# A change to a kernel

A Trainium2 kernel in raw Bass. Each change is traced through the code before it is run; then its result is given, and at the end why.

## The inputs

The reference program's inputs, by name, type and shape:

~~~text
x: float32 [4, 512, 512]
ctx_2048: float32 [4, 512, 512]
L0_ffn_attn_norm_w: float32 [512]
L0_ffn_q_w: float32 [2048, 512]
L0_ffn_k_w: float32 [512, 512]
L0_ffn_v_w: float32 [512, 512]
L0_ffn_o_w: float32 [512, 2048]
L0_ffn_q_norm_w: float32 [128]
L0_ffn_k_norm_w: float32 [128]
L0_ffn_ffn_norm_w: float32 [512]
L0_ffn_gate_w: float32 [8, 512]
L0_ffn_wg: float32 [8, 352, 512]
L0_ffn_wu: float32 [8, 352, 512]
L0_ffn_wd: float32 [8, 512, 352]
~~~

## The kernel

This version passes the check below. Parts that the changes do not touch are left out, as marked.

~~~python
import concourse.bass as bass
from concourse import mybir
from contextlib import ExitStack
F32 = mybir.dt.float32
F32R = mybir.dt.float32r
BF16 = mybir.dt.bfloat16
U32 = mybir.dt.uint32
I32 = mybir.dt.int32
ALU = mybir.AluOpType
ACT = mybir.ActivationFunctionType
AX = mybir.AxisListType
B, S, D = 4, 512, 512
P = 128
NT = B * S // P
TT = S // P
KC = D // P
HD = 128
HQ, HKV = 16, 4
G = HQ // HKV
E, I = 8, 352
# ... lines 21 to 29 left out
ROW = D + 3
RMS, W1, W2 = D, D + 1, D + 2
class Steps:
    def __init__(self, engine, sem, base=0):
        self.engine, self.sem, self.base, self.n = engine, sem, base, 0
    def done(self, ins):
        self.n += 1
        ins.then_inc(self.sem, 1)
    def wait(self):
        self.engine.wait_ge(self.sem, self.base + self.n)
    def chain(self, ins):
        self.done(ins)
        self.wait()
def rsqrt(nc, chain, out, x, t, u):
    chain(nc.vector.tensor_scalar(u.bitcast(U32), x.bitcast(U32), 1, None, ALU.logical_shift_right))
    chain(nc.vector.tensor_scalar(out.bitcast(I32), u.bitcast(I32), -1.0, RSQRT_MAGIC, ALU.mult, ALU.add))
# ... lines 46 to 49 left out
def build(nc, x, ctxT, w_attn, wqkvo, qn, kn, cos, sin, w_ffn, gate, wexp, ident_d, mask_d, dispf_d, disph_d, out):
    with ExitStack() as ctx:
        ident = ctx.enter_context(nc.sbuf_tensor("ident", [P, P], F32))
        logits = ctx.enter_context(nc.sbuf_tensor("logits", [P, NT, E], F32))
        wx_dram = nc.dram_tensor("wx_scratch", (E, 2, P, ECOLS), F32, kind="Internal").ap()
        row_dram = nc.dram_tensor("row_scratch", (B * S, ROW), F32, kind="Internal").ap()
        wcolf, extra = ctx.enter_context(nc.sbuf_tensor("wcolf", [P, KC], F32)), ctx.enter_context(nc.sbuf_tensor("extra", [P, NT, 3], F32))
        last_acc = ctx.enter_context(nc.sbuf_tensor("last_acc", [P, TT, D], F32))
# ... lines 58 to 61 left out
        ecum = ctx.enter_context(nc.sbuf_tensor("ecum", [P, E], I32))
        gu_in, dn_in = ([ctx.enter_context(nc.semaphore(f"{n}{i}")) for i in range(RING_WE)] for n in ("gu_in", "dn_in"))
        def load_expert(sp, e, down):
            for a in range(2):
                at = (e % RING_WE * 2 + a) * ECOLS
                if down:
                    sp.dma_start(we[:, at + KC * GU:at + ECOLS].bitcast(F32), wx_dram[e, a, :, KC * GU:ECOLS]).then_inc(dn_in[e % RING_WE], 16)
                else:
                    sp.dma_start(we[:, at:at + KC * GU].bitcast(F32), wx_dram[e, a, :, 0:KC * GU]).then_inc(gu_in[e % RING_WE], 16)
        idg, ids, eoff, eneed = (ctx.enter_context(nc.sbuf_tensor(n, [P, NTP], I32)) for n in ("idg", "ids", "eoff", "eneed"))
        first, second = (ctx.enter_context(nc.sbuf_tensor(n, [P, NTP], F32)) for n in ("first", "second"))
        xg = [ctx.enter_context(nc.sbuf_tensor(f"xg{i}", [P, ROW], F32)) for i in range(NG)]
        x_in = [ctx.enter_context(nc.semaphore(f"xg_in{i}")) for i in range(NG)]
        moe(nc, dispf_d, disph_d, load_expert, we, gu_in, dn_in, ident, logits, idg, ids, first, second, eoff, eneed, ecum, extra, xg, x_in, last_acc,
# ... lines 76 to 134 left out
ECOLS = KC * GU + IC * D
PIECES = [(k * GU + u * I, I, k) for k in range(KC) for u in range(2)] + [(KC * GU + n * IP, IP, None) for n in range(IC * D // IP)]
NPIECE = E * len(PIECES)
RING_E = 2
NIT = B * HKV
# ... lines 140 to 143 left out
RAW = ([("q", j, c) for j in range(3) for c in range(6)] + [("o", 0, c) for c in range(G)] + [("q", 3, c) for c in range(6)]
# ... lines 145 to 148 left out
def need(engine, sem, count):
    if count > 0:
        engine.wait_ge(sem, count)
def units(it, h, place):
    b, g = divmod(it, HKV)
    slot = (h, place)
    if b + 1 < B:
# ... lines 156 to 158 left out
    for kind, i in FILL.get(slot, ()):
        if (kind != "o" or it) and (it + 1 < NIT or kind in "ou"):
            yield kind, i
    if b + 1 < B:
# ... lines 163 to 173 left out
def mixer(nc, x, ctxT, w_attn, wqkvo, wexp, wx_dram, qn, kn, cos, sin, w_ffn, gate_d, ident_d, mask_d, ident, logits, wcolf, extra, last_acc,
          x2_saved, hid_added, row_dram, out):
    with ExitStack() as ctx:
        def sb(name, shape, dt=F32):
            return ctx.enter_context(nc.sbuf_tensor(name, shape, dt))
        def sem(name):
            return ctx.enter_context(nc.semaphore(name))
# ... lines 181 to 185 left out
        QS = [S - j * P for j in range(TT)]
        PT_AT = [sum(QS[:j]) for j in range(TT)]
        ws_dram = nc.dram_tensor("ws_scratch", (HKV, 2, P, NCH * CH), F32, kind="Internal").ap()
        identb, mask, mask_sb = sb("identb", [P, P], BF16), sb("mask", [P, P], BF16), sb("mask_sb", [P, P])
        tab = {(n, f): sb(f"tab_{n}_{f}", [P, TT, HD]) for n in "qk" for f in "cs"}
        wcol, gate = sb("wcol", [P, KC]), sb("gate", [P, KC, E])
        r2, hms = sb("r2", [P, NT]), sb("hms", [P, NT])
        acc = [last_acc] + [sb(f"acc{i}", [P, TT, D]) for i in range(1, RING_X)]
# ... lines 194 to 197 left out
        hT = [sb(f"hT_{n}", [P, KC, S], F32R) for n in ("hi", "lo")]
        rot = [sb(f"rot{i}", [P, R]) for i in range(2)]
        r = sb("r", [P, TT, R])
        qT = [sb(f"qT_{n}", [P, G, S], F32R) for n in ("hi", "lo")]
        kT = [[sb(f"kT{i}_{n}", [P, S], F32R) for n in ("hi", "lo")] for i in range(2)]
# ... lines 203 to 205 left out
        aT = [sb(f"aT_{n}", [P, RING_A, S], F32R) for n in ("hi", "lo")]
# ... lines 207 to 211 left out
        cb = sb("cb", [P, KC, S])
        camax, camaxall, cinv, cscale = (sb(n, [P, NB]) for n in ("camax", "camaxall", "cinv", "cscale"))
        xw = [sb(f"xw{i}", [P, D]) for i in range(2)]
        xm = sb("xm", [P, D])
# ... lines 216 to 218 left out
        first_rows = [xw[0][:, :], xw[1][:, :], prob[0][:, 0:D], prob[0][:, D:2 * D]]
# ... lines 220 to 230 left out
        bank = [ctx.enter_context(nc.psum_tensor(f"bank{i}", [P, S], F32)) for i in range(8)]
# ... lines 232 to 283 left out
        def _(sp):
            def load_x(f):
# ... lines 286 to 290 left out
                for t in range(TT):
                    sp.dma_start(acc[f % RING_X][:, t, :], x[f * S + t * P:f * S + (t + 1) * P, :]).then_inc(x_in[t], 16)
# ... lines 293 to 297 left out
            def load_raw(n):
                kind, j, c = RAW[n]
# ... lines 300 to 305 left out
                sp.dma_start(stage[n % RING_W], wqkvo[j, c if kind == "q" else QKV + c, :, :]).then_inc(stage_in[n % RING_W], 16)
            def load_exp(m):
# ... lines 308 to 312 left out
                e, (at, cols, _) = m // len(PIECES), PIECES[m % len(PIECES)]
                sp.dma_start(stage[n % RING_W][:, 0:cols], wexp[e, :, at:at + cols]).then_inc(stage_in[n % RING_W], 16)
            def save_exp(m):
                e, (at, cols, _) = m // len(PIECES), PIECES[m % len(PIECES)]
                sp.wait_ge(exp_hi, m + 1)
                sp.dma_start(wx_dram[e, 0, :, at:at + cols], ehi[m % RING_E][:, 0:cols].bitcast(F32)).then_inc(ehi_saved[m % RING_E], 16)
                sp.wait_ge(exp_lo, m + 1)
                sp.dma_start(wx_dram[e, 1, :, at:at + cols], stage[(NRAW + m) % RING_W][:, 0:cols]).then_inc(elo_saved[(NRAW + m) % RING_W], 16)
# ... lines 321 to 345 left out
            def save_x1(f):
                for t in range(TT):
                    sp.wait_ge(x1_ready, TT * f + t + 1)
                    sp.dma_start(out[f * S + t * P:f * S + (t + 1) * P, :], acc[f % RING_X][:, t, :]).then_inc(x1_saved, 16)
            def save_x2(rb):
                sp.wait_ge(o_added, TT * HKV * (rb + 1))
                sp.dma_start(row_dram[rb * S:(rb + 1) * S, 0:D].rearrange("(t p) d -> p t d", p=P), acc[rb % RING_X][:, :, :]).then_inc(x2_saved, 16)
# ... lines 353 to 366 left out
            for it in range(NIT):
# ... lines 368 to 370 left out
                if g == 0 and 1 <= b and b + 1 < B:
# ... lines 372 to 386 left out
                for h in range(G):
                    for place in range(1, 4):
                        for kind, m in units(it, h, place):
                            if kind == "ew":
# ... lines 391 to 393 left out
                        if (h, place) == (0, 3) and g == 2 and b + 1 < B:
                            save_x1(b + 1)
                            if b + 2 < B:
# ... lines 397 to 408 left out
            save_x2(B - 1)
            sp.wait_ge(x1_saved, 16 * TT * B)
# ... lines 411 to 415 left out
        def _(pool):
            def column_maxima(f):
                pool.wait_ge(camax_done, KC * (f + 1))
                nc.gpsimd.partition_all_reduce(camaxall[:, :], camax[:, :], P, bass.bass_isa.ReduceOp.max).then_inc(callmax_done, 1)
            def add_hidden(b):
                pool.wait_ge(x1_saved, 16 * TT * (b + 1))
                pool.wait_ge(o_added, TT * HKV * (b + 1))
                pool.dma_start(out[b * S:(b + 1) * S, :].rearrange("(t p) d -> p t d", p=P), acc[b % RING_X][:, :, :], accum_op=ALU.add).then_inc(hid_added, 16)
# ... lines 424 to 445 left out
            def normalise(it, h, q):
                pool.wait_ge(inverted, 16 * it + 4 * h + q + 1)
                p = prob[(G * it + h) % (LAG + 1)][:, P_AT[q]:P_AT[q] + KEYS[q]]
                nc.gpsimd.tensor_tensor(p, p, rtotal[:, 4 * h + q:4 * h + q + 1].broadcast_to([P, KEYS[q]]), ALU.mult).then_inc(prob_ready, 1)
            def tables():
# ... lines 451 to 460 left out
                for n in "qk":
                    for a in range(2):
                        sl = slice(a * H, (a + 1) * H)
                        other = hrow[n][:, 0:H] if a else wneg[n]
                        nc.gpsimd.tensor_tensor(tab[n, "c"][:, :, sl], c3, hrow[n][:, sl].unsqueeze(1).broadcast_to([P, TT, H]), ALU.mult).then_inc(table_step, 1)
                        nc.gpsimd.tensor_tensor(tab[n, "s"][:, :, sl], s3, other.unsqueeze(1).broadcast_to([P, TT, H]), ALU.mult).then_inc(table_step, 1)
# ... lines 467 to 472 left out
            for it in range(NIT):
# ... lines 474 to 477 left out
                for h in range(G):
                    normalise(it, h, 0)
                    normalise(it, h, 1)
                    for kind, i in units(it, h, 1):
                        if kind in work:
                            work[kind](i)
                    normalise(it, h, 2)
                    for place in (2, 3):
                        for kind, i in units(it, h, place):
                            if kind in work:
                                work[kind](i)
        @block.tensor
        def _(pe):
# ... lines 491 to 539 left out
            def last_transposes(t):
# ... lines 541 to 544 left out
                for k in range(KC):
                    last = nc.tensor.transpose(bank[AUX + t][:, k * P:(k + 1) * P], acc[(B - 1) % RING_X][:, t, k * P:(k + 1) * P], ident[:, :])
                last.then_inc(rt_done, 1)
            def last_route(t):
# ... lines 549 to 551 left out
                for k in range(KC):
                    last = nc.tensor.matmul(bank[PV][:, t * E:(t + 1) * E], r[:, t, k * P:(k + 1) * P], gate[:, k, :], start=(k == 0), stop=(k == KC - 1))
                last.then_inc(rl_done, 1)
            def route(rb, t):
                pe.wait_ge(tok_ready, TT * rb + t + 1)
                pe.wait_ge(gate_ready, 1)
                for k in range(KC):
                    last = nc.tensor.matmul(bank[AUX][:, 0:E], xT[:, k, :], gate[:, k, :], start=(k == 0), stop=(k == KC - 1))
# ... lines 560 to 582 left out
            def transpose_qk(j, i):
# ... lines 584 to 589 left out
                if i == 2 and j:
                    b, g = divmod(it, HKV)
                    if g == 1 and b + 1 < B:
                        pe.wait_ge(x1_ready, TT * (b + 1) + 3)
                    if g == 2 and b + 1 < B:
# ... lines 595 to 599 left out
                at = G * HD if i == 0 else (i - 1) * HD
                for t in range(TT):
                    last = nc.tensor.transpose(bank[TR[i]][:, t * P:(t + 1) * P], r[:, t, at:at + HD], ident[:, :])
# ... lines 603 to 620 left out
            def values(s, j):
# ... lines 622 to 627 left out
                nc.tensor.matmul(bank[PV][:, j * P:S], v[it % (LAG + 1)][:, j, :], pT[:, PT_AT[j]:PT_AT[j] + QS[j]],
# ... lines 629 to 659 left out
            for it in range(NIT):
# ... lines 661 to 665 left out
                def fill(h, place):
                    for kind, i in units(it, h, place):
                        if kind in work:
                            work[kind](i)
# ... lines 670 to 710 left out
        def _(act):
# ... lines 712 to 726 left out
            def dequantise_rows(f, t):
                act.wait_ge(xr_ready, TT * f + t + 1)
                row, back = (xw[t % 2], ascale[t % 2]) if f else (first_rows[t], ascale_all[:, t, :])
                for k in range(KC):
                    sl = slice(k * P, (k + 1) * P)
                    last = nc.scalar.activation(row[:, sl], row[:, sl], ACT.Copy, scale=back[:, k:k + 1])
                last.then_inc(xd_ready, 1)
            def copy_xT(f, t):
# ... lines 735 to 739 left out
                nc.scalar.activation(xT[:, :, :].rearrange("p k n -> p (k n)") if f else r[:, t, 0:D], tr_bank(f, t)[:, :], ACT.Copy).then_inc(xT_ready, 1)
# ... lines 741 to 787 left out
            def square_rows(rb, t):
                act.wait_ge(o_added, TT * (HKV * (rb + 1) - 1) + t + 1)
                act.wait_ge(xt_done, TT * min(rb + 3, B))
# ... lines 791 to 794 left out
            def last_copy(t):
                act.wait_ge(rt_done, NT - TT + t + 1)
                act.wait_ge(qk_tr, (G + 1) * NIT)
                nc.scalar.activation(r[:, t, 0:D], bank[AUX + t][:, :], ACT.Copy).then_inc(tok_ready, 1)
# ... lines 799 to 842 left out
            for dst, src in ((ident[:, :], ident_d), (wcol[:, :], w_attn), (cos_sb, cos), (sin_sb, sin),
                             (hrow["q"], qn.rearrange("(a d) -> a d", a=1).broadcast_to([P, HD])),
                             (hrow["k"], kn.rearrange("(a d) -> a d", a=1).broadcast_to([P, HD]))):
# ... lines 846 to 881 left out
            for it in range(NIT):
# ... lines 883 to 890 left out
                def fill(h, place):
                    for kind, i in units(it, h, place):
                        if kind in work:
                            work[kind](i)
# ... lines 895 to 915 left out
            square_rows(B - 1, 0)
            last_copy(0)
            square_rows(B - 1, 1)
            last_copy(1)
            square_rows(B - 1, 2)
            square_rows(B - 1, 3)
# ... lines 922 to 924 left out
        def _(dve):
            own = Steps(dve, dve_own)
            def rows_stats(f, t):
                dve.wait_ge(x_in[t], 16 * (f + 1))
                own.done(nc.vector.bn_stats(stats[:, t, :], acc[f % RING_X][:, t, :]))
            def rows_norm(f):
                own.wait()
                for t in range(TT):
                    own.done(nc.vector.bn_aggr(mv[:, t, :], stats[:, t, :]))
                own.wait()
# ... lines 935 to 938 left out
            def row_scales(f, t):
# ... lines 940 to 945 left out
                own.done(nc.vector.tensor_scalar(ascale[t % 2][:, :], a, -1.0 / FP8_MAX, None, ALU.mult))
            def first_scales():
# ... lines 948 to 950 left out
                own.done(nc.vector.tensor_scalar(ascale_all[:, :, :], amax_all[:, :, :], -1.0 / FP8_MAX, None, ALU.mult))
            def first_row_maxima(t):
                dve.wait_ge(xhat_ready, t + 1)
                own.done(nc.vector.tensor_reduce(amax_all[:, t, :], first_rows[t].rearrange("p (k d) -> p k d", d=P), AX.X, ALU.max, apply_absolute_value=True))
# ... lines 955 to 958 left out
            def first_spread():
# ... lines 960 to 962 left out
                nc.vector.tensor_copy(cmb[:, :], cmx[:, :].broadcast_to([NB, P])).then_inc(cm_spread, 1)
# ... lines 964 to 996 left out
            def add_product(f, t):
# ... lines 998 to 1002 left out
                own.done(nc.vector.bn_stats(stats2[:, t, :], a))
            def sum_norm(f):
                own.wait()
                for t in range(TT):
                    own.done(nc.vector.bn_aggr(mv2[:, t, :], stats2[:, t, :]))
                own.wait()
# ... lines 1009 to 1015 left out
            def hidden_norm(f):
                rows = slice(f * TT, (f + 1) * TT)
                own.done(nc.vector.tensor_scalar(hms[:, rows], ms[:, :], 0.5e-6, None, ALU.mult))
                rsqrt(nc, own.chain, r2[:, rows], ms[:, :], t1[:, :], t2[:, :])
                dve.sem_inc(r2_ready, 1)
# ... lines 1021 to 1048 left out
            def route_norm(rb):
                dve.wait_ge(squared, TT * (rb + 1))
                rows = slice(rb * TT, (rb + 1) * TT)
                own.chain(nc.vector.tensor_scalar(rms_in[:, :], rms_in[:, :], 1.0 / D, 1e-6, ALU.mult, ALU.add))
                rsqrt(nc, own.chain, rms[:, rows], rms_in[:, :], t1[:, :], t2[:, :])
                dve.sem_inc(rms_ready, 1)
            def keep_logits(rb, t):
                n = TT * rb + t
                dve.wait_ge(rl_done, n + 1)
                nc.vector.tensor_scalar(logits[:, n, :], bank[AUX][:, 0:E], extra[:, n, 0:1], None, ALU.mult).then_inc(lg_ready, 1)
            def rotate(j, t, kv):
                n, at, heads, name = (kv_bank(j, t)[:, 0:HD], G * HD, 1, "k") if kv else (q_bank(j, t)[:, :], 0, G, "q")
# ... lines 1061 to 1073 left out
                o = r[:, t, at:at + heads * HD].rearrange("p (h d) -> p h d", h=heads)
                o2 = rot[t % 2][:, at:at + heads * HD].rearrange("p (h d) -> p h d", h=heads)
                c, s = tab[name, "c"][:, t, :], tab[name, "s"][:, t, :]
                nc.vector.tensor_tensor(o, src, c.unsqueeze(1).broadcast_to([P, heads, HD]), ALU.mult)
                nc.vector.tensor_tensor(o2[:, :, 0:H], src[:, :, H:HD], s[:, 0:H].unsqueeze(1).broadcast_to([P, heads, H]), ALU.mult)
                last = nc.vector.tensor_tensor(o2[:, :, H:HD], src[:, :, 0:H], s[:, H:HD].unsqueeze(1).broadcast_to([P, heads, H]), ALU.mult)
# ... lines 1080 to 1082 left out
            def start_norms(j):
                b = j // HKV
                flat, u = ssum[:, :, :].rearrange("p t h -> p (t h)"), n1[:, :]
                own.chain(nc.vector.scalar_tensor_tensor(ssum[:, :, :], ssum[:, :, :], 0.5 / HD,
                                                         hms[:, b * TT:(b + 1) * TT].unsqueeze(2).broadcast_to([P, TT, G + 1]), ALU.mult, ALU.add))
                own.chain(nc.vector.tensor_scalar(u.bitcast(U32), flat.bitcast(U32), 1, None, ALU.logical_shift_right))
                nc.vector.tensor_scalar(rn[:, :, :].rearrange("p t h -> p (t h)").bitcast(I32), u.bitcast(I32), -1.0,
                                        RSQRT_MAGIC - 2.0 ** 22, ALU.mult, ALU.add).then_inc(norm_seed, 1)
            def first_norms():
# ... lines 1092 to 1097 left out
                dve.sem_inc(norm_done, 1)
            def apply_norms(j):
# ... lines 1100 to 1102 left out
                nc.vector.tensor_tensor(k, k, rn[:, :, G:G + 1].broadcast_to([P, TT, HD]), ALU.mult).then_inc(k_ready, 1)
# ... lines 1104 to 1138 left out
            own.wait()
# ... lines 1140 to 1159 left out
            nc.vector.tensor_tensor(gate[:, :, :], gate[:, :, :], wcolf[:, :].unsqueeze(2).broadcast_to([P, KC, E]), ALU.mult).then_inc(gate_ready, 1)
# ... lines 1161 to 1173 left out
            for it in range(NIT):
# ... lines 1175 to 1179 left out
                        "xr": lambda t: round_rows(b + 1, t), "cm": lambda _: ctx_maxima(b + 1), "cs": lambda _: ctx_scales(b + 1),
                        "cr": lambda k: round_ctx(b + 1, k), "xp": lambda t: add_product(b + 1, t), "yn": lambda _: sum_norm(b + 1),
                        "yr": lambda _: hidden_norm(b + 1), "ht": lambda t: lo_h(b + 1, t),
                        "rn": lambda _: route_norm(b - 1), "rl": lambda t: keep_logits(b - 1, t),
                        "wq": lambda c: lo_qkv(it + 2, c), "wo": lambda c: lo_o(it - 1, c), "ew": lo_exp}
                def fill(h, place):
                    for kind, i in units(it, h, place):
                        if kind in work:
                            work[kind](i)
                for h in range(G):
                    s = G * it + h - LAG
                    maxima(it, h, 0)
                    maxima(it, h, 1)
                    invert(it, h, 0)
                    invert(it, h, 1)
                    maxima(it, h, 2)
                    fill(h, 1)
                    invert(it, h, 2)
                    maxima(it, h, 3)
                    fill(h, 2)
                    invert(it, h, 3)
                    if s >= 0:
                        lo_attn(s)
                    fill(h, 3)
            for s in range(G * NIT - LAG, G * NIT):
                lo_attn(s)
            for t in range(TT):
                add_output(NIT - 1, t)
            route_norm(B - 1)
            dve.wait_ge(rl_done, NT)
            nc.vector.tensor_tensor(logits[:, NT - TT:NT, :], bank[PV][:, 0:TT * E].rearrange("p (t e) -> p t e", e=E),
                                    rms[:, NT - TT:NT].unsqueeze(2).broadcast_to([P, TT, E]), ALU.mult).then_inc(lg_ready, TT)
            dve.wait_ge(lg_ready, NT)
NTILE = B * S * 2 // P + E - 1
NTP = 40
RING_WE = 4
# ... lines 1216 to 1222 stand in the diff
    with ExitStack() as ctx:
        def sb(name, shape, dt=F32):
            return ctx.enter_context(nc.sbuf_tensor(name, shape, dt))
        def sem(name):
            return ctx.enter_context(nc.semaphore(name))
        half, ws = [sb(f"half{i}", [P, 1]) for i in range(2)], [sb(f"ws{i}", [P, 1]) for i in range(2)]
        xT = [[sb(f"xT{i}_{n}", [P, KC, P], F32R) for i in range(2)] for n in ("hi", "lo")]
        sg = [sb(f"sg{i}", [P, I]) for i in range(2)]
        h = [sb(f"hh{i}", [P, IP]) for i in range(2)]
        hT = [[sb(f"hT2_{i}_{n}", [P, IC, P], F32R) for i in range(2)] for n in ("hi", "lo")]
        y = [sb(f"y{i}", [P, D]) for i in range(3)]
        xtr = ctx.enter_context(nc.psum_tensor("xtr", [P, D], F32))
# ... lines 1235 to 1241 stand in the diff
        half_ready, ws_ready = sem("half_ready"), sem("ws_ready")
        pos, tot, rps = gu[0][0][:, 0:E * NT], gu[0][1][:, 0:E], htr[:, 0:2 * NTP]
        JT = 2 * NT
        dispf, disph = sb("dispf", [P, DISPF_COLS]), sb("disph", [P, DISPH_COLS // 2])
        onesb = sb("onesb", [P, P], BF16)
        top, den = sb("rtop", [P, NT]), sb("den", [P, NT])
        best, key = [sb(f"best{c}", [P, NT]) for c in range(2)], sb("key", [P, NT])
        prob, rest, eq = sb("rprob", [P, NT, E]), sb("rest", [P, NT, E]), sb("eq", [P, NT, E])
        c1, c2 = sb("c1", [P, NT, E]), sb("c2", [P, NT, E])
        chT, incl, excl = sb("chT", [P, E * NT], BF16), sb("incl", [P, E * NT], BF16), sb("excl", [P, E * NT], BF16)
        nt, cum, base, one8 = sb("nt", [P, E]), sb("cum", [P, E]), sb("tbase", [P, E]), sb("one8", [P, E])
        slot = sb("slot", [P, E * NT])
        sl, hi = sb("sl", [P, JT]), sb("hi", [P, JT])
        hib, lob = sb("hib", [P, JT], BF16), sb("lob", [P, JT], BF16)
        spare = we[:, (RING_WE - 1) * 2 * ECOLS:RING_WE * 2 * ECOLS].bitcast(BF16)
        oh, iotas = (spare[:, i * P * JT:(i + 1) * P * JT].rearrange("p (q n) -> p q n", n=JT) for i in range(2))
        same = spare[:, 2 * P * JT:2 * P * JT + NTP * JT].rearrange("p (i n) -> p i n", n=JT)
        rhs = spare[:, 3 * P * JT:3 * P * JT + 2 * NTP * JT].rearrange("p (v i n) -> p v i n", i=NTP, n=JT)
        zrow = sb("zrow", [P, D])
# ... lines 1261 to 1274 stand in the diff
        def _(sp):
            def landed(e, down):
                sp.wait_ge((dn_in if down else gu_in)[e % RING_WE], 32 * (e // RING_WE + 1))
                sp.sem_inc(dn_ready if down else gu_ready, 1)
            sp.dma_start(dispf[:, :], dispf_d).then_inc(f_in, 16)
            sp.dma_start(disph[:, :], disph_d).then_inc(h_in, 16)
            sp.wait_ge(zeroed, 1)
            sp.dma_start(out[B * S:B * S + P, :], zrow[:, :]).then_inc(pad_saved, 16)
            load_expert(sp, 0, False)
            load_expert(sp, 0, True)
            sp.wait_ge(pad_saved, 16)
            sp.sem_inc(up_done, 1)
            sp.sem_inc(down_done, 1)
            landed(0, False)
            landed(0, True)
            for i in range(NG):
                sp.wait_ge(x_in[i], 16)
            for e in range(1, RING_WE):
                load_expert(sp, e, False)
                load_expert(sp, e, True)
            for e in range(1, RING_WE):
                landed(e, False)
                landed(e, True)
            for e in range(RING_WE, E):
                tiles = sp.value_load(ecum[0:1, e - RING_WE:e - RING_WE + 1], min_val=1, max_val=NTILE + 1)
                sp.wait_ge(up_done, tiles)
                load_expert(sp, e, False)
                landed(e, False)
                sp.wait_ge(down_done, tiles)
                load_expert(sp, e, True)
                landed(e, True)
        @block.gpsimd
        def _(pool):
            def gather(i):
                pool.wait_ge(xtr_done, i - NG + 1)
                pool.wait_ge(h_ready, i - NG + 1)
                pool.wait_ge(ws_ready, i - NG + 1)
                pool.indirect_dma_start(xg[i % NG][:, :], None, row_dram, bass.IndirectOffsetOnAxis(ap=idg[:, i:i + 1], axis=0)).then_inc(x_in[i % NG], 16)
            nc.gpsimd.memset(zrow[:, :], 0.0).then_inc(zeroed, 1)
            nc.gpsimd.memset(onesb[:, :], 1.0).then_inc(consts, 1)
            nc.gpsimd.memset(one8[:, :], 1.0).then_inc(consts, 1)
            pool.wait_ge(consts, 2)
            pool.wait_ge(extra_saved, 16)
            pool.wait_ge(x2_saved, 16 * B)
            pool.dma_start(out[(B - 1) * S:B * S, :].rearrange("(t p) d -> p t d", p=P), last_acc[:, :, :], accum_op=ALU.add).then_inc(hid_added, 16)
            pool.wait_ge(sources, 1)
# ... lines 1321 to 1335 stand in the diff
                pe.wait_ge(x_in[i % NG], 16 * (i // NG + 1))
                if i:
                    pe.wait_ge(xT_ready, i)
                for k in range(KC):
                    last = nc.tensor.transpose(xtr[:, k * P:(k + 1) * P], xg[i % NG][:, k * P:(k + 1) * P], ident[:, :])
                last.then_inc(xtr_done, 1)
            def up(i, at):
                pe.wait_ge(xT_ready, i + 1)
                if i >= 2:
                    pe.wait_ge(h_ready, i - 1)
                for u in range(2):
                    for k in range(KC):
                        for n, (a, c) in enumerate(SPLITS):
                            last = nc.tensor.matmul(gu[i % 2][u][:, 0:I], xT[a][i % 2][:, k, :], we[:, bass.ds(at + (c * ECOLS + k * GU + u * I), I)],
                                                    start=(k == 0 and n == 0), stop=(k == KC - 1 and n == 2))
                last.then_inc(up_done, 1)
            def transposes_h(i):
                pe.wait_ge(h_ready, i + 1)
                if i:
                    pe.wait_ge(hT_ready, i)
                for c in range(IC):
                    last = nc.tensor.transpose(htr[:, c * P:(c + 1) * P], h[i % 2][:, c * P:(c + 1) * P], ident[:, :])
                last.then_inc(htr_done, 1)
            def down(i, at):
                pe.wait_ge(hT_ready, i + 1)
                if i >= 2:
                    pe.wait_ge(y_ready, i - 1)
                for c in range(IC):
                    for n, (a, b) in enumerate(SPLITS):
                        last = nc.tensor.matmul(dn[i % 2][:, :], hT[a][i % 2][:, c, :], we[:, bass.ds(at + (b * ECOLS + KC * GU + c * D), D)],
                                                start=(c == 0 and n == 0), stop=(c == IC - 1 and n == 2))
                last.then_inc(down_done, 1)
            def offset(i):
                return pe.value_load(eoff[0:1, i:i + 1], min_val=0, max_val=(RING_WE - 1) * 2 * ECOLS)
            def expert(i):
                return pe.value_load(eneed[0:1, i:i + 1], min_val=1, max_val=E)
            pe.wait_ge(consts, 2)
            pe.wait_ge(h_in, 16)
            pe.wait_ge(counted, 1)
            nc.tensor.matmul(tot, onesb[:, :], incl[:, :].rearrange("p (e t) -> p e t", t=NT)[:, :, NT - 1], start=True, stop=True)
            nc.tensor.matmul(pos, trib, chT[:, :], start=True, stop=False)
            nc.tensor.matmul(pos, onesb[:, :], excl[:, :], start=False, stop=True).then_inc(placed, 1)
            for n in range(JT):
                pe.wait_ge(onehots, 1 if n < NT else 2)
                last = nc.tensor.matmul(rps, oh[:, :, n], rhs[:, :, :, n], start=(n == 0), stop=(n == JT - 1))
            last.then_inc(inverted, 1)
            transposes(0)
            now, before = offset(0), None
            for i in range(NTILE):
                ahead = offset(i + 1) if i + 1 < NTILE else None
                pe.wait_ge(gu_ready, expert(i))
                up(i, now)
                if i + 1 < NTILE:
                    transposes(i + 1)
                if i:
                    pe.wait_ge(dn_ready, expert(i - 1))
                    down(i - 1, before)
                transposes_h(i)
                before, now = now, ahead
            pe.wait_ge(dn_ready, expert(NTILE - 1))
            down(NTILE - 1, before)
        @block.scalar
        def _(act):
# ... lines 1399 to 1405 stand in the diff
                act.wait_ge(xtr_done, i + 1)
                if i >= 2:
                    act.wait_ge(up_done, i)
                nc.scalar.activation(xT[0][i % 2][:, :, :], xtr[:, :].rearrange("p (k n) -> p k n", n=P), ACT.Copy).then_inc(xT_hi, 1)
            def hi_hidden(i):
                act.wait_ge(htr_done, i + 1)
                if i >= 2:
                    act.wait_ge(down_done, i)
                nc.scalar.activation(hT[0][i % 2][:, :, :], htr[:, 0:IP].rearrange("p (c n) -> p c n", n=P), ACT.Copy).then_inc(hT_hi, 1)
            act.wait_ge(shifted, 1)
            nc.scalar.activation(prob[:, :, :], prob[:, :, :], ACT.Exp).then_inc(exped, 1)
            act.wait_ge(h_in, 16)
            nc.scalar.activation(iotas[:, :, :], iotab.unsqueeze(2).broadcast_to([P, P, JT]), ACT.Copy).then_inc(spread, 1)
            act.wait_ge(weighed, 2)
            act.dma_start(row_dram[:, RMS:ROW].rearrange("(t p) d -> p t d", p=P), extra[:, :, :]).then_inc(extra_saved, 16)
            hi_x(0)
            for i in range(NTILE):
                act.wait_ge(up_done, i + 2)
                act.wait_ge(x_in[i % NG], 16 * (i // NG + 1))
                if i >= 2:
                    act.wait_ge(h_ready, i - 1)
                nc.scalar.activation(sg[i % 2][:, :], gu[i % 2][0][:, 0:I], ACT.Silu, scale=xg[i % NG][:, RMS:RMS + 1]).then_inc(silu_done, 1)
                if i + 1 < NTILE:
                    hi_x(i + 1)
                if i:
                    scale_y(i - 1)
                hi_hidden(i)
            scale_y(NTILE - 1)
        @block.vector
        def _(dve):
            own = Steps(dve, own_sem)
            row = [P, NT, E]
            V = nc.vector
            def wide(t):
                return t[:, :].unsqueeze(2).broadcast_to(row)
            def choose(values, c, chosen):
# ... lines 1442 to 1452 left out
            def slot_weight(i):
# ... lines 1454 to 1457 left out
                if i >= 2:
                    dve.wait_ge(y_ready, i - 1)
# ... lines 1460 to 1477 left out
            own.chain(V.tensor_scalar(den[:, :], den[:, :], 1e-9, None, ALU.add))
            own.chain(V.reciprocal(top[:, :], den[:, :]))
            for c in range(2):
                V.tensor_tensor(extra[:, :, 1 + c], best[c][:, :], top[:, :], ALU.mult).then_inc(weighed, 1)
            dve.wait_ge(placed, 1)
            dve.wait_ge(consts, 2)
            own.chain(V.tensor_scalar(nt[:, :], tot, 63.5, 1.0 / P, ALU.add, ALU.mult))
            own.chain(V.tensor_scalar(nt[:, :], nt[:, :], ROUND23, None, ALU.add))
            own.chain(V.tensor_scalar(nt[:, :], nt[:, :], ROUND23, None, ALU.subtract))
            own.chain(V.tensor_tensor_scan(cum[:, :], one8[:, :], nt[:, :], 0.0, ALU.mult, ALU.add))
            own.chain(V.tensor_tensor(base[:, :], cum[:, :], nt[:, :], ALU.subtract))
            own.chain(V.tensor_scalar(base[:, :], base[:, :], float(P), None, ALU.mult))
            own.chain(V.tensor_tensor(slot[:, :].rearrange("p (e t) -> p e t", t=NT), pos.rearrange("p (e t) -> p e t", t=NT),
                                      base[:, :].unsqueeze(2).broadcast_to([P, E, NT]), ALU.add))
            slots = slot[:, :].rearrange("p (e t) -> p t e", t=NT)
            own.done(V.tensor_tensor(c1[:, :, :], c1[:, :, :], slots, ALU.mult))
            own.chain(V.tensor_tensor(c2[:, :, :], c2[:, :, :], slots, ALU.mult))
            own.done(V.tensor_reduce(sl[:, 0:NT], c1[:, :, :], AX.X, ALU.add))
            own.chain(V.tensor_reduce(sl[:, NT:JT], c2[:, :, :], AX.X, ALU.add))
            own.chain(V.tensor_scalar(hi[:, :], sl[:, :], 63.5, 1.0 / P, ALU.subtract, ALU.mult))
            own.chain(V.tensor_scalar(hi[:, :], hi[:, :], ROUND23, None, ALU.add))
            own.chain(V.tensor_scalar(hi[:, :], hi[:, :], ROUND23, None, ALU.subtract))
            own.done(V.tensor_copy(hib[:, :], hi[:, :]))
            own.chain(V.scalar_tensor_tensor(lob[:, :], hi[:, :], -float(P), sl[:, :], ALU.mult, ALU.add))
            grid = [P, NTP, JT]
            dve.wait_ge(h_in, 16)
            own.chain(V.tensor_tensor(same[:, :, :], i40b.rearrange("p (i n) -> p i n", n=JT), hib[:, :].unsqueeze(1).broadcast_to(grid), ALU.is_equal))
            own.done(V.tensor_tensor(rhs[:, 0, :, :], same[:, :, :], code.unsqueeze(1).broadcast_to(grid), ALU.mult))
            own.chain(V.tensor_scalar(rhs[:, 1, :, :], same[:, :, :], pidx, None, ALU.mult))
            dve.wait_ge(spread, 1)
            for c in range(2):
                some = slice(c * NT, (c + 1) * NT)
                V.tensor_tensor(oh[:, :, some], iotas[:, :, some], lob[:, some].unsqueeze(1).broadcast_to([P, P, NT]), ALU.is_equal).then_inc(onehots, 1)
            own.chain(V.tensor_tensor(ge[:, :, :], tile_no.unsqueeze(2).broadcast_to([P, NTP, E]),
                                      cum[:, :].unsqueeze(1).broadcast_to([P, NTP, E]), ALU.is_ge))
# ... lines 1513 to 1518 stand in the diff
            own.done(V.tensor_scalar(ecum[:, :], cum[:, :], 1.0, None, ALU.add))
            dve.wait_ge(inverted, 1)
            own.chain(V.tensor_copy(res[:, :, :], rps.rearrange("p (v i) -> p v i", i=NTP)))
            own.done(V.tensor_scalar(second[:, :], res[:, 0, :], NT + 0.5, None, ALU.is_gt))
            own.done(V.tensor_scalar(first[:, :], res[:, 0, :], NT + 0.5, None, ALU.is_lt))
            own.chain(V.tensor_scalar(tmp[:, :], res[:, 0, :], 0.5, None, ALU.is_lt))
            own.chain(V.scalar_tensor_tensor(res[:, 0, :], second[:, :], -float(NT), res[:, 0, :], ALU.mult, ALU.add))
            own.chain(V.tensor_scalar(res[:, 0, :], res[:, 0, :], -1.0, 0.0, ALU.add, ALU.max))
            own.chain(V.scalar_tensor_tensor(res[:, 1, :], res[:, 0, :], float(P), res[:, 1, :], ALU.mult, ALU.add))
            V.tensor_copy(idg[:, :], res[:, 1, :]).then_inc(sources, 1)
            own.chain(V.scalar_tensor_tensor(ids[:, :], tmp[:, :], pad_row, res[:, 1, :], ALU.mult, ALU.add))
            dve.wait_ge(sources, 1)
            lo_x(0)
            for i in range(NTILE):
                dve.wait_ge(silu_done, i + 1)
                if i >= 2:
                    dve.wait_ge(htr_done, i - 1)
                nc.vector.scalar_tensor_tensor(h[i % 2][:, 0:I], gu[i % 2][1][:, 0:I], xg[i % NG][:, RMS:RMS + 1], sg[i % 2][:, :],
                                               ALU.mult, ALU.mult).then_inc(h_ready, 1)
                if i + 1 < NTILE:
                    lo_x(i + 1)
                dve.wait_ge(hT_hi, i + 1)
                if i >= 2:
                    dve.wait_ge(down_done, i)
                nc.vector.tensor_tensor(hT[1][i % 2][:, :, :], htr[:, 0:IP].rearrange("p (c n) -> p c n", n=P), hT[0][i % 2][:, :, :].bitcast(F32),
                                        ALU.subtract).then_inc(hT_ready, 1)
                slot_weight(i)
def kernel(x, ctx_2048, L0_ffn_attn_norm_w, L0_ffn_q_w, L0_ffn_k_w, L0_ffn_v_w, L0_ffn_o_w, L0_ffn_q_norm_w, L0_ffn_k_norm_w,
           L0_ffn_ffn_norm_w, L0_ffn_gate_w, L0_ffn_wg, L0_ffn_wu, L0_ffn_wd):
    import numpy as np
    import concourse.bacc as bacc
    from concourse.bass_utils import run_bass_kernel_spmd
    f = np.float32
    qT = np.asarray(L0_ffn_q_w).reshape(HKV, G * HD, D).transpose(0, 2, 1)
    kT = np.asarray(L0_ffn_k_w).reshape(HKV, HD, D).transpose(0, 2, 1)
    vT = np.asarray(L0_ffn_v_w).reshape(HKV, HD, D).transpose(0, 2, 1)
    oT = np.asarray(L0_ffn_o_w).T.reshape(HKV, G, HD, D)
    wqkvo = np.zeros((HKV, 10, P, 512), f)
    wqkvo[:, 0:4] = qT.reshape(HKV, KC, P, 512)
    kv = np.concatenate([kT, vT], axis=2).reshape(HKV, 2, 2, P, 2 * HD)
    wqkvo[:, 4:6] = kv.transpose(0, 1, 3, 2, 4).reshape(HKV, 2, P, 512)
    wqkvo[:, 6:10] = oT
    wexp = np.zeros((E, P, ECOLS), f)
    gu = np.concatenate([np.asarray(L0_ffn_wg), np.asarray(L0_ffn_wu)], axis=1).transpose(0, 2, 1).reshape(E, KC, P, GU)
    wexp[:, :, :KC * GU] = gu.transpose(0, 2, 1, 3).reshape(E, P, KC * GU)
    padded = np.zeros((E, IP, D), f)
    padded[:, :I] = np.asarray(L0_ffn_wd).transpose(0, 2, 1)
    wexp[:, :, KC * GU:] = padded.reshape(E, IC, P, D).transpose(0, 2, 1, 3).reshape(E, P, IC * D)
    gate = np.asarray(L0_ffn_gate_w).T.reshape(KC, P, E).transpose(1, 0, 2)
    p, jt = np.arange(P, dtype=f), np.arange(2 * NT)
    reset = np.ones((E, NT), f)
    reset[:, 0] = 0
# ... lines 1571 to 1577 stand in the diff
    disph = np.ascontiguousarray((disph.view(np.uint32) >> 16).astype(np.uint16)).view(f)
    freqs = (f(1.0) / np.power(f(1000000.0), np.arange(0, HD, 2, dtype=f) / f(HD), dtype=f)).astype(f)
    angle = np.outer(np.arange(S, dtype=f), freqs).astype(f)
    tables = [t.astype(f).reshape(TT, P, HD // 2).transpose(1, 0, 2).reshape(P, TT * HD // 2) for t in (np.cos(angle), np.sin(angle))]
    mask = np.where(np.arange(P)[None, :] > np.arange(P)[:, None], f(-1e30), f(0.0)).astype(f)
    arrays = {
        "x": np.asarray(x).reshape(B * S, D), "ctxT": np.asarray(ctx_2048).transpose(0, 2, 1), "w_attn": np.asarray(L0_ffn_attn_norm_w).reshape(KC, P).T,
        "wqkvo": wqkvo, "qn": np.asarray(L0_ffn_q_norm_w), "kn": np.asarray(L0_ffn_k_norm_w), "cos": tables[0], "sin": tables[1],
        "w_ffn": np.asarray(L0_ffn_ffn_norm_w).reshape(KC, P).T, "gate": gate, "wexp": wexp, "ident": np.eye(P, dtype=f), "mask": mask, "dispf": dispf, "disph": disph,
    }
    arrays = {f"in_{n}": np.ascontiguousarray(a) for n, a in arrays.items()}
    nc = bacc.Bacc("TRN2", target_bir_lowering=False, num_devices=1)
    args = [nc.dram_tensor(n, a.shape, mybir.dt.from_np(a.dtype), kind="ExternalInput").ap() for n, a in arrays.items()]
    out = nc.dram_tensor("out", (B * S + P, D), F32, kind="ExternalOutput").ap()
    build(nc, *args, out)
    r = run_bass_kernel_spmd(nc, [arrays], core_ids=[0])
    return r.results[0]["out"][:B * S].reshape(B, S, D)
~~~

## The check

Each version is built for the chip and then run in the instruction-level simulator with its race detector on. The run must end, and the outputs must be finite and agree with the reference within bounds. A version can fail by a data race, a semaphore race, a deadlock, NaN or inf, wrong values, a read of memory that it has not written, or a refusal by the build. The simulator fills memory that was never written with NaN and refuses most reads of bytes that still belong to an earlier tile.

## Change 1, to the kernel above

~~~diff
--- before.py
+++ after.py
@@ -1216,7 +1216,7 @@
 ROUND23 = 1.5 * 2.0 ** 23
 NG = 4
 EARLY = 2
-DISPF_COLS = 2 * E * NT + 2 + NTP
+DISPF_COLS = 2 * E * NT + 2 + 3 * NTP
 DISPH_COLS = 2 * P + 2 * NT + NTP * 2 * NT
 def moe(nc, dispf_d, disph_d, load_expert, we, gu_in, dn_in, ident, logits, idg, ids, first, second, eoff, eneed, ecum, extra, xg, x_in, last_acc,
         x2_saved, hid_added, row_dram, out):
@@ -1235,7 +1235,7 @@
         gu = [[ctx.enter_context(nc.psum_tensor(f"gu{i}_{u}", [P, D], F32)) for u in range(2)] for i in range(2)]
         htr = ctx.enter_context(nc.psum_tensor("htr", [P, D], F32))
         dn = [ctx.enter_context(nc.psum_tensor(f"dn{i}", [P, D], F32)) for i in range(2)]
-        y_out = sem("y_out")
+        y_out = [sem(f"y_out{i}") for i in range(3)]
         gu_ready, dn_ready, xT_hi, hT_hi = sem("gu_ready"), sem("dn_ready"), sem("exT_hi"), sem("ehT_hi")
         xtr_done, xT_ready, up_done, silu_done, h_ready = (sem(n) for n in ("xtr_done", "xT_ready", "eup_done", "esilu_done", "h_ready"))
         htr_done, hT_ready, down_done, y_ready, padded = (sem(n) for n in ("htr_done", "hT_ready", "edown_done", "y_ready", "padded"))
@@ -1261,14 +1261,16 @@
         res = sb("res", [P, 2, NTP])
         tmp, wrap = sb("tmp40", [P, NTP]), sb("wrap40", [P, NTP])
         ge = sb("ge", [P, NTP, E])
+        starts, owed = sb("starts", [P, 2, NTP]), sb("owed", [P, 2, NTP], I32)
         zeroed, pad_saved, extra_saved = sem("zeroed"), sem("pad_saved"), sem("extra_saved")
         f_in, h_in, own_sem, shifted, exped = sem("dispf_in"), sem("disph_in"), sem("down_own"), sem("shifted"), sem("exped")
-        spread, sources = sem("spread"), sem("sources")
+        spread, sources, owed_ready, out_free = sem("spread"), sem("sources"), sem("owed_ready"), sem("out_free")
         consts, counted, placed, weighed, onehots, inverted = (sem(n) for n in ("dconsts", "counted", "placed", "weighed", "onehots", "dinverted"))
         block = ctx.enter_context(nc.Block())
         at = 2 * E * NT
         reset_f, order = dispf[:, 0:E * NT], dispf[:, E * NT:at].rearrange("p (t e) -> p t e", e=E)
         pidx, pad_row, tile_no = dispf[:, at:at + 1], dispf[:, at + 1:at + 2], dispf[:, at + 2:at + 2 + NTP]
+        landed_by = dispf[:, at + 2 + NTP:at + 2 + 3 * NTP].rearrange("p (d i) -> p d i", i=NTP)
         table = disph[:, :].bitcast(BF16)
         trib, iotab, code, i40b = table[:, 0:P], table[:, P:2 * P], table[:, 2 * P:2 * P + JT], table[:, 2 * P + JT:2 * P + JT + NTP * JT]
         @block.sync
@@ -1321,15 +1323,22 @@
             for i in range(NG):
                 pool.indirect_dma_start(xg[i][:, :], None, row_dram, bass.IndirectOffsetOnAxis(ap=idg[:, i:i + 1], axis=0)).then_inc(x_in[i], 16)
             pool.wait_ge(hid_added, 16 * B)
+            def other_rows(i):
+                back = range(1, min(i, 2) + 1)
+                counts = [pool.value_load(owed[0:1, d - 1, i:i + 1], min_val=1, max_val=16 * NTILE) for d in back]
+                pool.wait_ge(y_ready, i + 1)
+                for d, count in zip(back, counts):
+                    pool.wait_ge(y_out[(i - d) % 3], count)
+                pool.sem_inc(out_free, 1)
+            pool.wait_ge(owed_ready, 1)
             for i in range(NTILE):
-                pool.wait_ge(y_ready, i + 1)
+                other_rows(i)
+                pool.indirect_dma_start(out, bass.IndirectOffsetOnAxis(ap=ids[:, i:i + 1], axis=0), y[i % 3][:, :], None,
+                                        compute_op=ALU.add).then_inc(y_out[i % 3], 16)
                 if i + NG < NTILE:
                     gather(i + NG)
-                if i:
-                    pool.wait_ge(y_out, 16 * i)
-                pool.indirect_dma_start(out, bass.IndirectOffsetOnAxis(ap=ids[:, i:i + 1], axis=0), y[i % 3][:, :], None,
-                                        compute_op=ALU.add).then_inc(y_out, 16)
-            pool.wait_ge(y_out, 16 * NTILE)
+            for k in range(3):
+                pool.wait_ge(y_out[k], 16 * len(range(k, NTILE, 3)))
         @block.tensor
         def _(pe):
             def transposes(i):
@@ -1399,7 +1408,7 @@
             def scale_y(i):
                 act.wait_ge(down_done, i + 2)
                 if i >= 3:
-                    act.wait_ge(y_out, 16 * (i - 2))
+                    act.wait_ge(y_out[i % 3], 16 * (i // 3))
                 act.wait_ge(ws_ready, i + 1)
                 nc.scalar.activation(y[i % 3][:, :], dn[i % 2][:, :], ACT.Copy, scale=ws[i % 2][:, :]).then_inc(y_ready, 1)
             def hi_x(i):
@@ -1513,6 +1522,11 @@
             own.chain(V.tensor_reduce(tmp[:, :], ge[:, :, :], AX.X, ALU.add))
             own.done(V.tensor_scalar(eneed[:, :], tmp[:, :], float(E - 1), 1.0, ALU.min, ALU.add))
             own.chain(V.tensor_scalar(tmp[:, :], tmp[:, :], float(E - 1), None, ALU.min))
+            for d in range(2):
+                own.done(V.tensor_tensor(starts[:, d, 1:NTP], tmp[:, 1:NTP], tmp[:, 0:NTP - 1], ALU.not_equal))
+            own.wait()
+            own.chain(V.tensor_tensor(starts[:, :, 1:NTP], starts[:, :, 1:NTP], landed_by[:, :, 1:NTP], ALU.mult))
+            V.tensor_scalar(owed[:, :, 1:NTP], starts[:, :, 1:NTP], 1.0, None, ALU.max).then_inc(owed_ready, 1)
             own.chain(V.tensor_scalar(wrap[:, :], tmp[:, :], RING_WE - 0.5, -float(RING_WE), ALU.is_gt, ALU.mult))
             own.chain(V.tensor_tensor(tmp[:, :], tmp[:, :], wrap[:, :], ALU.add))
             own.chain(V.tensor_scalar(eoff[:, :], tmp[:, :], float(2 * ECOLS), None, ALU.mult))
@@ -1571,7 +1585,7 @@
     every = np.ones((P, 1), f)
     dispf = np.concatenate([
         every * reset.reshape(1, -1), every * np.tile(E - np.arange(E, dtype=f), NT)[None, :], p[:, None], B * S + p[:, None],
-        every * np.arange(NTP, dtype=f)[None, :]], axis=1).astype(f)
+        every * np.arange(NTP, dtype=f)[None, :], every * np.concatenate([16 * ((np.arange(NTP) - d) // 3 + 1) for d in (1, 2)])[None, :]], axis=1).astype(f)
     disph = np.concatenate([
         (p[:, None] < p[None, :]).astype(f), every * p[None, :], every * (jt % NT + 1 + NT * (jt // NT)).astype(f)[None, :],
         every * np.repeat(np.arange(NTP, dtype=f), 2 * NT)[None, :]], axis=1).astype(f)
~~~

### Trace

1. The hunks, in order.
 - `DISPF_COLS` grows by 2·NTP = 80 columns.
 - `y_out` becomes three semaphores, one per y slot.
 - SBUF tiles `starts` (F32) and `owed` (I32), both [P, 2, NTP], are new, as are semaphores `owed_ready` and `out_free` and the view `landed_by`.
 - The Pool loop gains `other_rows(i)`. The scatter moves ahead of `gather(i + NG)`, and the wait `y_out >= 16*i` before each scatter goes.
 - `scale_y` waits on `y_out[i % 3]`.
 - VectorE gains code that computes `owed` between the `tmp` min and `wrap`.
 - The host array gains 2·NTP columns.

2. Sizes. NT = 2048/128 = 16, E = 8, NTP = 40, NTILE = 4096/128 + 7 = 39. The old `DISPF_COLS` is 256+2+40 = 298 and the new one is 378. The host concatenation gives 128+128+1+1+40+80 = 378. In `landed_by`, at = 256, so it spans 298 to 378, which is 80 columns viewed as (2, 40). The host list for d = 1 comes first, then d = 2, matching `(d i)`. Growth per partition is 320 + 320 + 320 = 960 bytes. The full total cannot be formed from the printed lines.

3. Host values: `16 * ((i - d) // 3 + 1)`. For i = 1, d = 1 this is 16. For i = 4, d = 1, tile 3 is the second on slot 0, giving 32. For i = 38, d = 2, tile 36 gives 16·13 = 208. So the value is the count that `y_out[(i-d)%3]` reaches once tile i-d has landed. At i = 0 the numpy floor gives -1//3+1 = 0, and column 0 is not read.

4. VectorE code. `tmp` holds min(number of experts finished, 7), that is, the expert of each tile, and `own.chain` completes it. `starts[:, d, 1:NTP]` compares `tmp[:, 1:]` with `tmp[:, 0:NTP-1]` for both d: 1.0 where tile i begins a new expert. Two `own.done` calls and `own.wait` cover both writes. The multiply with `landed_by` is chained, then max with 1 is written to I32 `owed`. Every operand is in SBUF with matching shapes: [P, 39] and [P, 2, 39]. Column 0 of `starts` and `owed` is unwritten and unread. `landed_by` comes from the `f_in` load, the same DMA that supplies `tile_no`, which the preceding `ge` instruction already reads.

5. Later writes to `tmp`: the chained `wrap` reads it and then `tmp` is overwritten. The readers in `starts` finished at `own.wait`. `owed` reads only `starts`, which is not written again. Its completion is counted by `owed_ready`, and the only reader waits for that. No hazard.

6. What does `owed` mean at run time? At an expert change it is the full count for tile i-d; otherwise it is 1. The wait `y_out[(i-d)%3] >= 1` is nearly always met. The idea is that tiles of one expert name disjoint rows, since a token picks an expert only once. So scatters of one expert may overlap, while at a change the previous two must have landed.

7. Question: are older tiles landed, and are both distances covered when the change lies one tile earlier? Take tiles 0, 1 of expert 0 and tiles 2, 3 of expert 1.
 - At i = 2, starts = 1: waits are for tile 1 (`y_out[1]` >= 16) and tile 0 (`y_out[0]` >= 16).
 - At i = 3, starts = 0: waits are >= 1 only, but tiles 0 and 1 already landed before tile 2 was issued, in Pool program order.
 - For tile i-3 and older, `pool.wait_ge(y_ready, i + 1)` implies `scale_y(i)` passed `y_out[i % 3] >= 16*(i//3)`. For i = 3 this is 16, tile 0; for i = 38 it is 16·12 = 192, tiles 2 to 35. It is therefore transitive over everything up to i-3.
 Data ordering across experts holds.

8. Padding rows. `ids` for an empty slot is `tmp * pad_row + res1`, with pad_row = B*S + p. An empty slot has res0 = 0, clamped to 0, and res1 equals pidx times a match, 0 when empty. So the row is 2048 + p for slot p. Two tiles of one expert can only both contain padding if padding is outside the last tile; ranks fill in order, so only the last tile of an expert is partial. What about tiles past the last expert? `tmp` there is min(8, 7) = 7, the same value as expert 7. With, for example, 36 used tiles, tiles 36, 37, 38 are wholly padding and carry expert 7, as does tile 35, which is partial. Then starts = 0 for 36, 37 and 38.

9. Follow that. Tile 36 accumulates into rows 2048..2175, every p. Tile 37 does the same, and its wait for tile 36 is `y_out[0] >= 1`. `y_out[0]` already holds 16·12 = 192 from tiles 0..33, so it passes at once. Tile 37's `y_ready` depends on `y_out[1]` for tile 34 only. Two accumulating scatters into the same pad rows can therefore be in flight with nothing ordering them. The Trainium skill's DMA page states that an accumulate reads and writes later with nothing holding the bytes, and that only the earlier DMA's semaphore orders it.

10. Does this affect an output? Rows past B·S are cut off by `[:B * S]`, so values are unharmed, but a race detector sees DRAM access. Does the padding tail always exist? Total tiles = sum of ceil(count_e/128), between 32 and 39. All 39 are needed only when the counts leave seven extra partial tiles. With counts summing to 4096 = 32·128 and random residues, about 36 tiles is typical, so 2 or 3 pure padding tiles are common. One padding tile after a partial tile already shares pad rows with it.

11. Does the detector resolve the runtime indices? A static treatment of an indirect scatter would take all of `out` as written, and then even tiles 0 and 1 of one expert would conflict. A treatment by actual rows shows the tail conflict. An accumulate-add pair might be exempted as commuting; the printed lines do not say. The added `sem_inc(out_free, 1)` has no waiter printed.

12. Semaphore race question. Does `y_out[k] >= 16*m` have increments from two in-flight DMAs? Scatter i+3 on the slot needs `y_ready` i+4, hence `scale_y(i+3)`, which waits for scatter i's full count. So only one DMA per semaphore is in flight, unlike a shared stream. The wait `>= 1` for d can be met by a partial count: at i = 1, `y_out[0] >= 1` while scatter 0 is raising it to 16. That is an intermediate value, met by any of 16 engine increments, and the skill says such a value does not tell which bytes landed. Nothing depends on it except order, so a wait at 1 is a weak point for a strict checker, though the same DMA owns all 16.

13. Remaining places. `gather(i + NG)` after the scatter keeps its own waits `xtr_done`, `h_ready`, `ws_ready` >= i+1. These are implied by `y_ready` i+1, so no cycle. `scale_y` at i = 3 waits for scatter 0, already issued after `y_ready` 1. The final waits are 16·13 for each k, as 39/3 = 13. Pool's `value_load` of `owed[0:1, d-1, i:i+1]` is on I32 in SBUF, max 16·39 = 624 >= 208. `idg` gathers touch `row_dram`, not `out`. No deadlock shows.

14. Weighing. Capacity, arithmetic and slot reuse close. The open access is the accumulate into rows 2048 to 2175 from successive padding tiles sharing expert number 7, unordered after the removal of the `16 * i` wait. The removed full serialisation is the only line that ordered it. The forecast is a data race on `out`, with a pass possible if the checker lets accumulating scatters overlap.

Verdict before the run: it fails with a data race (chance of passing: 42 in 100).

### Result

The version failed with a semaphore race.

~~~text
SemaphoreRace: Pool (I-15708) waits for semaphore $216 y_out0 >= 1, which can be met part-way through Pool (I-15690) (incremented it to 16): on hardware the wait may pass before all of it has landed.
~~~

## Trying a fix

Step 12 found it: at i = 1 the floor 1 in `owed` makes Pool's `y_out0 >= 1` pass inside scatter 0's rise to 16. The floor must be a whole count, 16. Step 9's unordered padding tiles are the neighbouring fault; each must count as a change.

~~~diff
--- before.py
+++ after.py
@@ -1326,5 +1326,5 @@
             def other_rows(i):
                 back = range(1, min(i, 2) + 1)
-                counts = [pool.value_load(owed[0:1, d - 1, i:i + 1], min_val=1, max_val=16 * NTILE) for d in back]
+                counts = [pool.value_load(owed[0:1, d - 1, i:i + 1], min_val=16, max_val=16 * NTILE) for d in back]
                 pool.wait_ge(y_ready, i + 1)
                 for d, count in zip(back, counts):
@@ -1522,10 +1522,9 @@
             own.chain(V.tensor_reduce(tmp[:, :], ge[:, :, :], AX.X, ALU.add))
             own.done(V.tensor_scalar(eneed[:, :], tmp[:, :], float(E - 1), 1.0, ALU.min, ALU.add))
+            for d in range(2):
+                own.done(V.scalar_tensor_tensor(starts[:, d, 1:NTP], tmp[:, 0:NTP - 1], float(E - 1), tmp[:, 1:NTP], ALU.min, ALU.not_equal))
             own.chain(V.tensor_scalar(tmp[:, :], tmp[:, :], float(E - 1), None, ALU.min))
-            for d in range(2):
-                own.done(V.tensor_tensor(starts[:, d, 1:NTP], tmp[:, 1:NTP], tmp[:, 0:NTP - 1], ALU.not_equal))
-            own.wait()
             own.chain(V.tensor_tensor(starts[:, :, 1:NTP], starts[:, :, 1:NTP], landed_by[:, :, 1:NTP], ALU.mult))
-            V.tensor_scalar(owed[:, :, 1:NTP], starts[:, :, 1:NTP], 1.0, None, ALU.max).then_inc(owed_ready, 1)
+            V.tensor_scalar(owed[:, :, 1:NTP], starts[:, :, 1:NTP], 16.0, None, ALU.max).then_inc(owed_ready, 1)
             own.chain(V.tensor_scalar(wrap[:, :], tmp[:, :], RING_WE - 0.5, -float(RING_WE), ALU.is_gt, ALU.mult))
             own.chain(V.tensor_tensor(tmp[:, :], tmp[:, :], wrap[:, :], ALU.add))
~~~

A wait for 16 counts the slot's first scatter whole; later scatters on that slot start only after it landed. Comparing the unclamped number, 8 on padding tiles, with the clamped previous one, at most 7, makes every padding tile wait for its two predecessors. Early tiles wait for whole scatters already issued, so no cycle arises. The main risks are a detector that takes all of `out` for each scatter and a refusal of `not_equal` in `scalar_tensor_tensor`. Chance of passing: 80 in 100.

The patched version failed with a data race.

~~~text
RaceCondition: Single-core race (core 0)
WRITE(tmp40) without proper synchronization with prior op READ(tmp40) which is DVE instruction #1996, but this WRITE is only synchronized with DVE instructions through #1993.
Prior Instruction I-25625 : DVE TensorScalarPtr out=[dt.float32@starts_set+41:[[80, 128], [1, 39]]] in=[dt.float32@tmp40_set:[[40, 128], [1, 39]], 7, dt.float32@tmp40_set+1:[[40, 128], [1, 39]]] op0=AluOpType.min reverse0=False op1=AluOpType.not_equal reverse1=False apply_transpose=False is_tensor_scalar_addr=False is_scalar_tensor_tensor=True is_tensor_tensor_scan=False negate_second_output=False  update:S[down_own]++1
[cut]
~~~

### A second try, on top of the first

The run reports no semaphore race now, though it does not show whether the first fault is gone: VectorE met a new race that the first patch made. The prior READ is the d = 1 comparison: its output `starts_set+41` is one row of 40 plus column 1, and it reads `tmp40_set` and `tmp40_set+1`, 39 elements each. The WRITE to `tmp40` fits the clamp, which the patch moved behind the loop in place of `own.wait()`. Each comparison only raises `down_own` through `own.done`; the last wait before the clamp is the one chained to the `tmp` reduce, so the clamp is synchronised only through #1993, short of #1996. The message is cut after that. The clamp must wait for both comparisons, so `own.wait()` returns in front of it; its own chain still covers the multiply and `wrap`.

~~~diff
--- before.py
+++ after.py
@@ -1524,4 +1524,5 @@
             for d in range(2):
                 own.done(V.scalar_tensor_tensor(starts[:, d, 1:NTP], tmp[:, 0:NTP - 1], float(E - 1), tmp[:, 1:NTP], ALU.min, ALU.not_equal))
+            own.wait()
             own.chain(V.tensor_scalar(tmp[:, :], tmp[:, :], float(E - 1), None, ALU.min))
             own.chain(V.tensor_tensor(starts[:, :, 1:NTP], starts[:, :, 1:NTP], landed_by[:, :, 1:NTP], ALU.mult))
~~~

The added wait covers `eneed` and both comparisons before `tmp` is overwritten, and later steps are chained. It adds no increment, so `down_own` counts stay aligned, and nothing it waits for depends on another engine, so no deadlock follows. What remains untested is the Pool loop: the floor of 16 and the padding order should hold there, but a detector that treats each scatter as touching all of `out` would still refuse overlapping tiles of one expert. Chance of passing: 82 in 100.

The patched version passed the check.

The run confirms that the whole patch passes; it was not run on a chip. No run tested the padding comparison alone. The first try's "at i = 1" fits the code: the message names no tile and `y_out0` is also read at i = 2 with d = 2, but Pool waits on it at i = 1 first, with no earlier wait that covers scatter 0. The patch cures the partial count and orders the padding tiles. It gives up overlap of some scatters among tiles 0 to 3, even within one expert. The first try's "must be a whole count, 16" is too strict: by the code a floor of 0 also meets no partial count and keeps that overlap, but it was not run.

## Why change 1 failed

The rule that decides the case is in the Trainium skill's DMA page: engines post separate increments, and a value short of the full count does not tell which bytes have landed. Before the change, `pool.wait_ge(y_out, 16 * i)` counted whole scatters and let no two overlap.

With the floor at 16, the wait at i = 4, d = 1 without a change needs only tile 0's scatter. Tile 3's may be in flight, but its increments are ordered after those that the wait counts, so they do not race with it.

The second run shows that the checker does not accept program order alone on VectorE when `tmp` is overwritten while a comparison that reads it at a shifted offset may be running. The second try's `own.wait()` supplies that order.

On a chip the early pass would release a scatter of the same expert. Its token rows are disjoint provided a token's two choices differ, and nothing printed uses `out_free`. For this pair only the checker objects; not run on a chip.

The trace in hindsight. Step 12 reached the lines: "at i = 1, `y_out[0] >= 1` while scatter 0 is raising it to 16". It then called this "a weak point for a strict checker, though the same DMA owns all 16", as if one owner made a partial count acceptable. Step 14 left the place out of its ranking.

Step 6's "nearly always met" hid the case too: for each slot's first scatter, waited on at i = 1 to 4, the count starts at 0.

Steps 8 to 10 named a second fault, padding tiles accumulating into the same 128 rows. That depends on the routing and can arise only at the tail, long after tile 1; no run shows it. The patched version orders these tiles by treating each as a change, since the unclamped 8 differs from a clamped number of at most 7.

The first try moved the clamp behind the comparisons and dropped the wait between them, although step 5 had rested the safety of overwriting `tmp` on `own.wait`.

To carry over. When a wait on a DMA semaphore takes its count from computed data, check that every value it can take, including the "no wait" default, is a full multiple of 16, above all on the semaphore's first use when it still stands at 0. When a repair moves an overwrite behind new readers that read at a shifted offset, keep a wait between them.
